# Start of the kernel: finer input loads for the first adjacency tile and the first two batch elements, with the ScalarE, VectorE and TensorE prologue reordered to match

A Trainium2 kernel in raw Bass, reviewed for correctness before it was run.

## The reference

~~~python
import numpy as np
import jax
import jax.numpy as jnp
def _softmax(x, axis=-1):
    return jax.nn.softmax(x, axis=axis)
def _gelu(x):
    return jax.nn.gelu(x, approximate=True)
def _silu(x):
    return jax.nn.silu(x)
def _sigmoid(x):
    return jax.nn.sigmoid(x)
def _layernorm(x, axis=-1, eps=1e-05):
    m = jnp.mean(x, axis=axis, keepdims=True)
    v = jnp.var(x, axis=axis, keepdims=True)
    return (x - m) / jnp.sqrt(v + eps)
def _scatter_add(tgt, idx, src, axis=0):
    return tgt.at[idx].add(src)
def _segment_sum(src, seg, n):
    return jax.ops.segment_sum(src, seg, n)
kernel_name = 'mk_adj_resnorm_d2_adj_r2_282e44'
def setup_inputs(seed: int=0):
    np.random.seed(seed)
    _w = jnp.asarray
    def _rec_inputs():
        import jax
        import jax.numpy as jnp
        _gk = jax.random.key(seed)
        x = -0.0002928 + 1 * jax.random.normal(jax.random.fold_in(_gk, 1), (8, 1024, 128), jnp.float32)
        _a = jax.random.bernoulli(jax.random.fold_in(_gk, 2), 0.00390625, (1024, 1024))
        _a = jnp.logical_or(_a, jnp.swapaxes(_a, -1, -2))
        _a = jnp.logical_or(_a, jnp.eye(1024, dtype=bool))
        _af = _a.astype(jnp.float32)
        _af = _af * jax.random.uniform(jax.random.fold_in(_gk, 3), (1024, 1024), jnp.float32, 0.05, 1)
        adj = _af
        return (x, adj)
    x, adj = _rec_inputs()
    def _L0_gnn_setup():
        import jax, jax.numpy as jnp
        import numpy as np
        N = 2048
        NFEAT, NHID, NCLASS = (128, 256, 128)
        B = 4
        def _slconv(x, adj, S, W):
            support = jnp.einsum('bnf,fh->bnh', x, W)
            weighting = adj * S
            return jnp.einsum('nm,bmh->bnh', weighting, support)
        key = jax.random.key(seed)
        ks = jax.random.split(key, 6)
        x = jax.random.normal(ks[0], (B, N, NFEAT), dtype=jnp.float32)
        adj = jax.random.uniform(ks[1], (N, N), dtype=jnp.float32)
        S = jnp.ones((N, N), dtype=jnp.float32)
        W1 = jax.random.normal(ks[2], (NFEAT, NHID), dtype=jnp.float32) / np.sqrt(NFEAT)
        W2 = jax.random.normal(ks[3], (NHID, 2 * NHID), dtype=jnp.float32) / np.sqrt(NHID)
        W3 = jax.random.normal(ks[4], (2 * NHID, NCLASS), dtype=jnp.float32) / np.sqrt(2 * NHID)
        return {'x': x, 'adj': adj, 'S': S, 'W1': W1, 'W2': W2, 'W3': W3}
    _L0_gnn_all = _L0_gnn_setup()
    _L0_gnn_in = {k: v for k, v in _L0_gnn_all.items() if k in ('W1', 'W2', 'W3')}
    del _L0_gnn_all
    def _L1_gnn_setup():
        import jax, jax.numpy as jnp
        import numpy as np
        B, T, D, H = (64, 1024, 128, 128)
        MAX_SKIP = 4
        def _lstm_last(Wih, Whh, bih, bhh, xs):
            N, _, Hd = xs.shape
            bias = bih + bhh
            def step(carry, x_t):
                h, c = carry
                g = x_t @ Wih.T + h @ Whh.T + bias
                i, f, gg, o = jnp.split(g, 4, axis=-1)
                c = jax.nn.sigmoid(f) * c + jax.nn.sigmoid(i) * jnp.tanh(gg)
                h = jax.nn.sigmoid(o) * jnp.tanh(c)
                return ((h, c), None)
            init = (jnp.zeros((N, Hd), xs.dtype), jnp.zeros((N, Hd), xs.dtype))
            (h_last, _), _ = jax.lax.scan(step, init, jnp.swapaxes(xs, 0, 1))
            return h_last
        key = jax.random.key(seed)
        ks = jax.random.split(key, 8)
        s = 0.05
        x = jax.random.normal(ks[0], (B, T, D), jnp.float32)
        adj = jax.random.uniform(ks[1], (T, T), jnp.float32) / T
        Wg0 = jax.random.normal(ks[2], (D, H), jnp.float32) * s
        bg0 = jnp.zeros((H,), jnp.float32)
        Wg1 = jax.random.normal(ks[3], (H, H), jnp.float32) * s
        bg1 = jnp.zeros((H,), jnp.float32)
        Wih = jax.random.normal(ks[4], (MAX_SKIP, 4 * H, H), jnp.float32) * s
        Whh = jax.random.normal(ks[5], (MAX_SKIP, 4 * H, H), jnp.float32) * s
        bih = jax.random.normal(ks[6], (MAX_SKIP, 4 * H), jnp.float32) * s
        bhh = jax.random.normal(ks[7], (MAX_SKIP, 4 * H), jnp.float32) * s
        return dict(x=x, adj=adj, Wg0=Wg0, bg0=bg0, Wg1=Wg1, bg1=bg1, Wih=Wih, Whh=Whh, bih=bih, bhh=bhh)
    _L1_gnn_all = _L1_gnn_setup()
    _L1_gnn_in = {k: v for k, v in _L1_gnn_all.items() if k in ('Wg0', 'bg0', 'Wg1', 'bg1', 'Wih', 'Whh', 'bih', 'bhh')}
    del _L1_gnn_all
    return {'x': x, 'adj': adj, 'L0_gnn_W1': _L0_gnn_in['W1'], 'L0_gnn_W2': _L0_gnn_in['W2'], 'L0_gnn_W3': _L0_gnn_in['W3'], 'L1_gnn_Wg0': _L1_gnn_in['Wg0'], 'L1_gnn_bg0': _L1_gnn_in['bg0'], 'L1_gnn_Wg1': _L1_gnn_in['Wg1'], 'L1_gnn_bg1': _L1_gnn_in['bg1'], 'L1_gnn_Wih': _L1_gnn_in['Wih'], 'L1_gnn_Whh': _L1_gnn_in['Whh'], 'L1_gnn_bih': _L1_gnn_in['bih'], 'L1_gnn_bhh': _L1_gnn_in['bhh']}
def reference(x, adj, L0_gnn_W1, L0_gnn_W2, L0_gnn_W3, L1_gnn_Wg0, L1_gnn_bg0, L1_gnn_Wg1, L1_gnn_bg1, L1_gnn_Wih, L1_gnn_Whh, L1_gnn_bih, L1_gnn_bhh):
    import jax
    import jax.numpy as jnp
    def _L0_gnn_ref(x, adj, S, W1, W2, W3):
        import jax, jax.numpy as jnp
        import numpy as np
        N = 2048
        NFEAT, NHID, NCLASS = (128, 256, 128)
        B = 4
        def _slconv(x, adj, S, W):
            support = jnp.einsum('bnf,fh->bnh', x, W)
            weighting = adj * S
            return jnp.einsum('nm,bmh->bnh', weighting, support)
        h = jax.nn.relu(_slconv(x, adj, S, W1))
        h = jax.nn.relu(_slconv(h, adj, S, W2))
        return _slconv(h, adj, S, W3)
    def _L1_gnn_ref(x, adj, Wg0, bg0, Wg1, bg1, Wih, Whh, bih, bhh):
        import jax, jax.numpy as jnp
        import numpy as np
        B, T, D, H = (64, 1024, 128, 128)
        MAX_SKIP = 4
        def _lstm_last(Wih, Whh, bih, bhh, xs):
            N, _, Hd = xs.shape
            bias = bih + bhh
            def step(carry, x_t):
                h, c = carry
                g = x_t @ Wih.T + h @ Whh.T + bias
                i, f, gg, o = jnp.split(g, 4, axis=-1)
                c = jax.nn.sigmoid(f) * c + jax.nn.sigmoid(i) * jnp.tanh(gg)
                h = jax.nn.sigmoid(o) * jnp.tanh(c)
                return ((h, c), None)
            init = (jnp.zeros((N, Hd), xs.dtype), jnp.zeros((N, Hd), xs.dtype))
            (h_last, _), _ = jax.lax.scan(step, init, jnp.swapaxes(xs, 0, 1))
            return h_last
        h = jax.nn.relu(jnp.einsum('ts,bsh->bth', adj, x @ Wg0 + bg0))
        h = jax.nn.relu(jnp.einsum('ts,bsh->bth', adj, h @ Wg1 + bg1))
        Bv, Tv, Hd = h.shape
        for p in range(1, MAX_SKIP + 1):
            nw = Tv // p
            wins = h[:, :nw * p, :].reshape(Bv * nw, p, Hd)
            last = _lstm_last(Wih[p - 1], Whh[p - 1], bih[p - 1], bhh[p - 1], wins)
            idx = jnp.arange(nw) * p + (p - 1)
            h = h.at[:, idx, :].set(last.reshape(Bv, nw, Hd))
        return h
    x = _layernorm(x + _L0_gnn_ref(x, adj, adj, L0_gnn_W1, L0_gnn_W2, L0_gnn_W3), axis=-1)
    x = _layernorm(x + _L1_gnn_ref(x, adj, L1_gnn_Wg0, L1_gnn_bg0, L1_gnn_Wg1, L1_gnn_bg1, L1_gnn_Wih, L1_gnn_Whh, L1_gnn_bih, L1_gnn_bhh), axis=-1)
    return x
_drawn_inputs = setup_inputs
def setup_inputs(seed=0):
    import zlib
    import numpy as np
    out = dict(_drawn_inputs(seed))
    spreads = {'L1_gnn_bg0': (0.0, 0.1), 'L1_gnn_bg1': (0.0, 0.487)}
    factors = {'L1_gnn_Whh': 8.0, 'L1_gnn_bih': 3.003, 'L1_gnn_bhh': 3.059}
    for name, (base, spread) in spreads.items():
        noise = np.random.default_rng([zlib.crc32(name.encode()), seed]).standard_normal(out[name].shape)
        drawn = base * np.exp(spread * noise) if base else spread * noise
        out[name] = jnp.asarray(drawn.astype(out[name].dtype))
    for name, factor in factors.items():
        out[name] = (out[name] * factor).astype(out[name].dtype)
    return out
~~~

## The kernel before

This version passed the check below.

Parts that the change does not touch are left out, as marked.

~~~python
from collections import namedtuple
from contextlib import ExitStack
import numpy as np
import concourse.bass as bass
import concourse.mybir as mybir
F32 = mybir.dt.float32
F32R = mybir.dt.float32r
I32 = mybir.dt.int32
ALU = mybir.AluOpType
ACT = mybir.ActivationFunctionType
P = 128
BANK = 512
BANKS = 8
HI, LO = 0, 1
EPS = 1e-5
LN_STEPS = 2 + 2 + 4 + 3
SKIPS = 4
GI, GF, GG, GO = range(4)
BLOCKS, RUNS = 4, 12
RUN, PITCH = 86, 88
PER_BLOCK = RUNS // BLOCKS
OPEN_BLOCK = PER_BLOCK * RUN
def node_order(n):
    return np.arange(n).reshape(n // BLOCKS, BLOCKS).T.reshape(n)
def build(nc, x, adj_t, w1, w2, w3, wg0, bg0, wg1, bg1, wih_t, whh_t, bih, bhh, xn, out):
    B, N, F = x.shape[0], P * x.shape[2], x.shape[3]
    H1, H2 = w1.shape[1], w2.shape[1]
    MT = N // P
    QUARTER = MT // 2
    HALVES = N // BANK
    K2, K3 = H1 // P, H2 // P
    PAIRS = B // 2
# ... lines 33 to 35 left out
    with ctx:
# ... lines 37 to 45 left out
        KB = 1024
        adj_at = place(2 * MT * N * 4)
        adj = sb("adj", [P, 2, MT, N], F32R, adj_at)
        node_at = place(8 * KB)
        node = sb("node", [P, 2, N], F32R, node_at)
        node_raw = sb("node_raw", [P, N], F32, node_at + 4 * N)
        big_at = place(32 * KB)
# ... lines 53 to 89 left out
        xb = sb("xb", [P, B, MT, F], F32, xb_at)
        xp = xb[:, B - 2:B]
        lw_raw_at = late_at - 4 * (2 * SKIPS - 1) * G4
        assert lw_raw_at >= s3t_at + 8 * KB
        lw_raw = sb("lw_raw", [P, 2 * SKIPS - 1, G4], F32, lw_raw_at)
        WIDE, NARROW = BANK + 2, 4 * RUN
# ... lines 96 to 117 left out
        OUT_BEFORE_LATE = 4
# ... lines 119 to 131 left out
        NORMS = 3 * MT
        stats = sb("stats", [P, NORMS, 6], F32)
        mv = sb("mv", [P, NORMS, 2], F32)
        took_wait = sb("took_wait", [P, 2], F32)
        newton = sb("newton", [P, 3, NORMS], F32)
        assert top[0] <= nc.sbuf_usable_end
        ps = ctx.enter_context(nc.psum_tensor("ps", [P, BANKS, BANK], F32))
        def sem(name):
            return ctx.enter_context(nc.semaphore(name))
        x_in = [sem("x0_in"), sem("x1_in")]
        warm_set = sem("warm_set")
        xp_in = sem("xp_in")
        xn_out = sem("xn_out")
        xb_in = sem("xb_in")
        x_diff = sem("x_diff")
        adj_in = [sem(f"adj_in{m}") for m in range(MT)]
        w1_in = sem("w1_in")
        w0_in = sem("w0_in")
        lw_in = sem("lw_in")
        eye_set = sem("eye_set")
        const_set = sem("const_set")
        own = sem("own")
        ln_step = sem("ln_step")
        cell_step = sem("cell_step")
        sq_done = sem("sq_done")
        sq_act = sem("sq_act")
        adj_used = sem("adj_used")
        a_mm, a_hi, a_lo = sem("a_mm"), sem("a_hi"), sem("a_lo")
        a_ln = sem("a_ln")
        b_mm, b_hi, b_lo = sem("b_mm"), sem("b_hi"), sem("b_lo")
        acc_step = sem("acc_step")
# ... lines 163 to 169 left out
        cell_done = sem("cell_done")
        tanh_done = sem("tanh_done")
        h_done = sem("h_done")
        runs_set = sem("runs_set")
        fin_mm = sem("fin_mm")
        fin_add = sem("fin_add")
        shift_set = sem("shift_set")
        out_ready = sem("out_ready")
        open_set = sem("open_set")
        out_early, out_done = sem("out_early"), sem("out_done")
        out_part = [sem("out_part0"), sem("out_part1"), sem("out_part2")]
        rows_done = [sem("rows_done0"), sem("rows_done1")]
        A3 = MT // 2
        B11, T1, T3, T2, B21, B22, T4 = range(7)
        S1, S4, S2 = range(3)
        PRE = ["adj0 left", "x0 first", "adj0 right", "x1 first", "x0 rest", "adj1 left", "adj1 right",
               "adj2 left", "adj2 right", "x1 rest", "adj3 left", "adj3 right", "adj4", "adj5", "adj6", "w1", "adj7"]
        X_FIRST, HALVED = 2, 4
        def prepared(name):
            return PRE.index(name) + 1
        def h2_names(e, half, g0, g1):
            return [f"{e} h2 {half} {g}" for g in range(g0, g1)]
        ORDER = (1, 5, 6, 3, 7, 2, 4)
        def seven(e):
            return [f"{e} P{v}" for v in ORDER]
        def w1_names(e, u0, u1):
            return [f"{e} w1 {u}" for u in range(u0, u1)]
        MM_MIDDLE = (h2_names(0, 0, 0, K3) + h2_names(0, 1, 0, 2) + ["0 s3 0"] + h2_names(0, 1, 2, K3)
                     + w1_names(1, 0, 2) + ["0 s3 1"] + w1_names(1, 2, 4))
        MM_H2 = h2_names(1, 0, 0, K3) + h2_names(1, 1, 0, 2) + ["1 s3 0"] + h2_names(1, 1, 2, K3)
        MM_TAIL = (MM_MIDDLE + seven(1)[:3] + ["flip 0 0", "flip 0 1"] + seven(1)[3:] + MM_H2
                   + ["flip 1 0", "1 s3 1", "s P1", "flip 1 1"] + seven("s")[1:] + ["back C12", "back C22", "back C11"])
        MM_TAIL_LAST = (MM_MIDDLE + seven(1) + MM_H2
                        + ["turn 0 0", "turn 1 0", "1 s3 1", "turn 0 1", "turn 1 1", "a3 first"]
                        + [f"a3 {u}" for u in range(A3)])
        PLAIN = ["0 C11", "0 C12", "0 C21", "0 C22"]
        MM_FIRST = ["x0 0", "x0 1", "x1 0", "x1 1"] + w1_names(0, 0, 4) + PLAIN + MM_TAIL
        MM_START = (["x P1", "back C21", "x P5", "x P6", "x P3", "x P7", "x P2"] + w1_names(0, 0, 2) + ["x P4"]
                    + w1_names(0, 2, 4) + seven(0))
        MM_NEXT, MM_LAST = MM_START + MM_TAIL, MM_START + MM_TAIL_LAST
# ... lines 210 to 213 left out
        C_ORDER = ("C12", "C22", "C11", "C21")
# ... lines 215 to 218 left out
        HI_TAIL = (HI_H1 + ["s raw 0 0", "s raw 0 1", "s B22"] + hi_second(1, *C_ORDER)
                   + ["s raw 1 0", "s B11", "s T1", "s T2", "s T3", "s raw 1 1", "s p1", "s B21", "s T4", "n B11",
                      "n B22", "n B21", "n T1", "n T3", "n T2", "n T4", "s C11"])
        HI_FIRST = (PRE + X_H1 + ["S2"] + h2_names(0, 0, 0, K3) + ["S3"] + h2_names(0, 1, 0, 2) + ["S4"]
                    + h2_names(0, 1, 2, K3) + HI_TAIL)
        HI_START = ["x p1", "x C12", "x C22", "x C11", "0 raw 0", "0 raw 1", "0 B11", "0 T1", "0 raw 2", "0 raw 3",
                    "x C21", "0 T2", "0 B22", "0 p1", "0 T4", "0 T3", "0 B21"]
        HI_NEXT = HI_START + hi_second(0, *C_ORDER) + HI_TAIL
        HI_LAST = (HI_START + hi_second(0, *C_ORDER) + HI_H1 + hi_second(1, *C_ORDER)
                   + ["s3 0 0", "s3 1 0", "s3 0 1", "s3 1 1", "n x"] + FROM_A11)
        LO_C = ("C12 sum", "C12", "C22 sum", "C22", "C11", "C21 sum", "C21")
# ... lines 230 to 232 left out
        LO_ONE = (["1 T1 sum", "1 B11", "0 s3t 1", "1 T2 sum", "1 T1", "1 T4 sum", "1 T2", "1 T3 sum", "1 B22", "1 q",
                   "1 T3", "1 B21", "1 T4", "1 r"] + lo_second(1, *LO_C))
        X_DIFFS = ("T1", "T2", "T3", "T4")
        LO_TAIL = LO_ONE + ["s T1 sum", "s B11", "1 s3t 1", "s T2 sum", "s T1", "s T3 sum", "s B22", "s T4 sum", "s T2",
                            "s T3", "s B21", "s q", "s T4", "n B11", "s r", "n B22", "n B21", "n T1", "n T3", "n T2",
                            "n T4", "s C12 sum", "s C22 sum", "s C21 sum"]
        BLOCK_SUMS = ["S1 sum", "S2 sum", "S3 sum", "S4 sum"]
        before_sums = X_H1.index("S1")
        LO_FIRST = (PRE + X_H1[:before_sums] + BLOCK_SUMS + X_H1[before_sums:] + ["S2"] + h2_names(0, 0, 0, K3) + ["S3"] + h2_names(0, 1, 0, 2) + ["0 s3t 0", "S4"]
                    + h2_names(0, 1, 2, K3) + LO_TAIL)
        SUMS = ["sum a11 2", "sum a11 3", "sum 0", "sum 1", "sum 2", "sum 3"]
        BACK = ("C12", "C22", "C11", "C21")
        LO_START = [f"sum {name}" for name in BACK] + ["x q", "x r", "x C12 sum", "x C12", "x C22 sum", "x C22", "x C11", "0 T1 sum", "0 B11",
                           "x C21 sum", "0 T2 sum", "0 T1", "0 T4 sum", "0 T2", "0 T3 sum", "0 B22", "x C21", "0 q",
                           "0 T3", "0 B21", "0 T4", "0 r"]
        LO_NEXT = LO_START + lo_second(0, *LO_C) + LO_TAIL
        LO_LAST = (LO_START + lo_second(0, *LO_C) + LO_ONE + ["s3 0 0", "s3 1 0", "1 s3t 1", "s3 0 1", "s3 1 1", "n x"])
        TABLES = {"mm": (MM_FIRST, MM_NEXT, MM_LAST), "hi": (HI_FIRST, HI_NEXT, HI_LAST),
# ... lines 251 to 268 left out
        OF_X = {"B11": (1, 0), "B12": (0, 0), "B21": (1, 1), "B22": (0, 1)}
        def x_block(name):
            e, v = OF_X[name]
            return xp[:, e, v * QUARTER:(v + 1) * QUARTER, :].rearrange("p t c -> p (t c)")
        def square_tile(m):
            return sx_raw[:, S4:S2 + 1, m // QUARTER, m % QUARTER, :]
        def square_half(m, half):
            return sx_raw[:, S4 + half, m // QUARTER, m % QUARTER, :]
        def left_of(m):
            return square_half(m, 0)
        def right_of(m):
            return square_half(m, 1)
        def adj_part(i, m, cols):
            if cols is square_tile:
                return adj[:, i, m, :].rearrange("p (c n) -> p c n", c=2)
            return adj[:, i, m, 0:BANK] if cols is left_of else adj[:, i, m, BANK:N]
        BANK_OF = {"x0 0": 0, "x0 1": 1, "x1 0": 2, "x1 1": 3,
                   "x a": 0, "x e": 1, "x b": 2, "x c": 3, "0 w1 0": 4, "0 w1 1": 5, "0 w1 2": 6, "0 w1 3": 7,
# ... lines 287 to 297 left out
        def c_block(e, name, part):
            n = {"C11": (0, 0), "C12": (1, 0), "C21": (0, 1), "C22": (1, 1)}[name]
            if e == "s":
                return a3_out[:, ("C21", "C22", "C12", "C11").index(name), :]
            cols = slice(n[1] * BANK, (n[1] + 1) * BANK)
            if e == "x":
                if part == "raw":
                    return (node_raw, y1_raw)[n[0]][:, cols]
                return (node, y1)[n[0]][:, part, cols]
            return y2_raw[:, n[0], cols] if part == "raw" else y2[:, part, n[0], cols]
        BLOCK = {"B11": B11, "T1": T1, "T2": T2, "B22": B22, "T3": T3, "B21": B21, "T4": T4}
# ... lines 309 to 312 left out
        PLAIN_AT = {"C11": "a", "C12": "b", "C21": "e", "C22": "c"}
        def h1_part(of, part, u, t=None):
            one, other = ((B11, T3), (B21, B22))[u // 2]
            tiles = [[P, 2]] if t is None else []
            return bass.AP(tensor=of, offset=(2 * one + part) * BANK + (u % 2 * 2 + (t or 0)) * P,
                           ap=[[7 * 2 * BANK, P], *tiles, [2 * (other - one) * BANK, 2], [1, P]])
        LW = 2 * SKIPS - 1
        B_PRE = MT
        ADDED = 7
        B_MM = 8
        GB = 6
        def splits(slot):
            return slot < B - 1
        def units_of(slot):
            return [item[:2] for item in items(slot) if not isinstance(item, Step)
                    and (item[0] in ("wg0", "wg1") or item[0] in ("adj_x", "adj_h") and item[3] == MT)]
        def unit_at(slot, name, i):
            return units_of(slot).index((name, i))
# ... lines 331 to 340 left out
        WINDOWS = {1: BANK, 2: N // 2, 3: 4 * RUN, 4: 3 * RUN}
        X, Y, Z = 0, 1, 2
# ... lines 343 to 349 left out
        FIRST = [("adj_x", 0, 0, 6), ("rowsum",), ("adj_x", 0, 6, 8), ("adj_x", 1, 0, 5), ("bias",), ("wg0", 0), ("adj_x", 1, 5, 8), ("adj_h", 0, 0, 2),
                 ("wg0", 1), ("adj_h", 0, 2, 4), ("adj_h", 1, 0, 4), ("weights",), ("adj_h", 0, 4, 8), ("adj_h", 1, 4, 8), ("split",), ("wg1", 0), ("wg1", 1)]
        SECOND = [("pair_stats",), ("adj_x", 0, 0, 8), ("adj_x", 1, 0, 4), step(Y, 1, 0), ("adj_x", 1, 4, 8), ("wg0", 0), ("wg0", 1),
                  step(Y, 1, 0, BANK), ("pair_root",), ("adj_h", 0, 0, 8), step(Y, 2, 0), ("adj_h", 1, 0, 8), ("split",), ("wg1", 0),
                  step(Y, 2, 1), ("wg1", 1)]
        SLOT = [step(Y, 1, 0), ("stats", 0, 8, 3), ("adj_x", 0, 0, 8), ("ahead",), step(X, 3, 0),
# ... lines 356 to 361 left out
        THIRD = [("adj_x", 0, 0, 8), step(Y, 1, 0), ("ahead",), step(X, 3, 0),
# ... lines 363 to 368 left out
        DRAIN = [("ahead",), ("stats", 0, 8, 3), ("adj_x", 0, 0, 8), step(Y, 1, 0), ("adj_x", 1, 0, 7),
# ... lines 370 to 373 left out
        LAST = [step(Z, 1, 0), step(Y, 2, 1, back=2), step(X, 4, 1, back=3, held=True),
# ... lines 375 to 384 left out
        SLOTS = B + 1
        OPEN_TILES = (BLOCKS - 1) * MT // BLOCKS
        LAST_PARTS = [item[1:3] for item in LAST if not isinstance(item, Step) and item[0] in ("scale", "shift")
                      and item[3] == 1]
        BY_PARTS = B - 1 - len(rows_done)
# ... lines 390 to 397 left out
        TWO_ROOTS = B - 2
        NORM_COLUMN = {B - 3: MT, B - 2: 0, B - 1: 2 * MT}
# ... lines 400 to 439 left out
        PER_SLOT = {
# ... lines 441 to 449 left out
        AHEAD = {k: [sum(f(m) for m in range(n)) for n in range(SLOTS + 1)] for k, f in PER_SLOT.items()}
        LOOP0 = 3
        TURNS = (B - 1 - LOOP0) // 2
        PER_TURN = {k: v[LOOP0 + 2] - v[LOOP0] for k, v in AHEAD.items()}
# ... lines 454 to 493 left out
        def span(u):
            return slice(0, u.n)
        def h_in(slot, back):
            return ht_last if slot - back == B - 1 else ht
# ... lines 498 to 527 left out
            return part.rearrange("q (a b s v) -> q s b a v", a=PER_BLOCK, s=2, v=PITCH)[:, odd, :, :, 0:RUN]
        def loop_slot_steps_match():
            for slot in (LOOP0, LOOP0 + 1):
                for k in range(len(steps_of(slot))):
                    assert needs(slot, k) == needs(slot + 2, k)
                    if needs(slot, k) is not None:
                        assert high_count(slot, k - needs(slot, k)) == high_count(slot + 2, k - needs(slot, k))
        loop_slot_steps_match()
        def whh(p):
            return SKIPS + p - 2
        def f32(ap):
            return ap.bitcast(F32)
        block = ctx.enter_context(nc.Block())
        @block.sync
        def _(sp):
            def load_x(j):
                sp.dma_start(xp[:, j], x[j]).then_inc(x_in[j], 16)
            for m in range(MT):
                sp.dma_start(square_tile(m), adj_t[m * P:(m + 1) * P, :].rearrange("p (c n) -> p c n", c=2)
                             ).then_inc(adj_in[m], 16)
                if m == 0:
                    load_x(0)
                    load_x(1)
                if m == 4:
                    sp.dma_start(w0_raw[:, 0:H1], w1).then_inc(w1_in, 16)
            sp.dma_start(w0_raw[:, H1:H1 + K2 * H2].rearrange("p (k g) -> p k g", k=K2),
                         w2.rearrange("(k p) g -> p k g", p=P)).then_inc(w0_in, 16)
            sp.dma_start(w0_raw[:, H1 + K2 * H2:].rearrange("p (k g) -> p k g", k=K3),
                         w3.rearrange("(k p) g -> p k g", p=P)).then_inc(w0_in, 16)
            for k, small in enumerate((wg0, wg1, bg0, bg1)):
                sp.dma_start(wg_raw[:, k, :], small).then_inc(lw_in, 16)
            sp.dma_start(lb_raw[:, 0, :], bih).then_inc(lw_in, 16)
            sp.dma_start(lb_raw[:, 1, :], bhh).then_inc(lw_in, 16)
            def load_pair(of):
                src = x[2 * of:2 * of + 2] if isinstance(of, int) else x[bass.ds(of * 2, 2)]
                sp.dma_start(xp[:], src.rearrange("b p t c -> p b t c")).then_inc(xp_in, 16)
            def store_pair(of):
                dst = xn[2 * of:2 * of + 2] if isinstance(of, int) else xn[bass.ds(of * 2, 2)]
                sp.dma_start(dst.rearrange("b p t c -> p b t c"), xp[:]).then_inc(xn_out, 16)
            sp.wait_ge(a_lo, prepared("x1 rest"))
            load_pair(1)
            sp.wait_ge(a_lo, reached("lo", 0, "n T4"))
# ... lines 570 to 587 left out
            for m in range(MT):
                sp.dma_start(adj_raw[:, m, :], adj_t[m * P:(m + 1) * P, :]).then_inc(adj_in[m], 16)
            with sp.Fori(0, OUT_BEFORE_LATE) as b:
                sp.wait_ge(out_ready, b + 2)
# ... lines 592 to 640 left out
        def _(pe):
# ... lines 642 to 652 left out
            A_BLOCK = {1: lambda i, t: adj[:, i, t, 0:BANK], 2: lambda i, t: adj[:, i, QUARTER + t, 0:BANK],
# ... lines 654 to 656 left out
            B_BLOCK = {1: "B11", 2: "B21", 3: "B22", 4: "T4", 5: "T1", 6: "T2", 7: "T3"}
            def block_product(dst, v, start, e=None):
                for t in range(QUARTER):
                    tile = slice(t * P, (t + 1) * P)
                    for a, b in ((HI, HI), (HI, LO), (LO, HI)):
                        last = pe.matmul(dst, seven_block(e, B_BLOCK[v], a)[:, tile], A_BLOCK[v](b, t),
# ... lines 663 to 665 left out
            def first_tiles():
                def hi_by_now(name):
                    pe.wait_ge(a_hi, prepared(name))
                def lo_by_now(name):
                    pe.wait_ge(a_lo, prepared(name))
                X0, X1 = (node, "x0"), (node_b, "x1")
                def term(elem, m, half, a, b):
                    of, name = elem
                    pe.matmul(bank(f"{name} {half}"), of[:, a, m * P:(m + 1) * P],
                              adj[:, b, m, half * BANK:(half + 1) * BANK],
                              start=(m == 0 and (a, b) == (HI, HI)), stop=False)
                def by_half(elem, m, half):
                    of, name = elem
                    product(bank(f"{name} {half}"), lambda i: of[:, i, m * P:(m + 1) * P],
                            lambda i: adj[:, i, m, half * BANK:(half + 1) * BANK],
                            False, True).then_inc(a_mm, 1)
                for m in range(MT):
                    names = ([f"adj{m} left", f"adj{m} right"] if m < HALVED else [f"adj{m}"] * HALVES)
                    if m == 0:
                        hi_by_now("x0 first")
                        term(X0, m, 0, HI, HI)
                        lo_by_now("adj0 left")
                        term(X0, m, 0, HI, LO)
                        hi_by_now("adj0 right")
                        term(X0, m, 1, HI, HI)
                        lo_by_now("x0 first")
                        term(X0, m, 0, LO, HI)
                        term(X0, m, 1, LO, HI)
                        lo_by_now("adj0 right")
                        term(X0, m, 1, HI, LO)
                        idle_products(IDLE[0])
                    elif m == 2:
                        lo_by_now("x0 rest")
                        for half in range(HALVES):
                            hi_by_now(names[half])
                            term(X0, m, half, HI, HI)
                            term(X0, m, half, LO, HI)
                            lo_by_now(names[half])
                            term(X0, m, half, HI, LO)
                    if m in (0, 2):
                        hi_by_now(("x1 first", "x1 rest")[m // 2])
                        for half in range(HALVES):
                            term(X1, m, half, HI, HI)
                            term(X1, m, half, HI, LO)
                        lo_by_now(("x1 first", "x1 rest")[m // 2])
                        for half in range(HALVES):
                            term(X1, m, half, LO, HI)
                        if m == 0:
                            idle_products(IDLE[1])
                    elif m < HALVED:
                        for half in range(HALVES):
                            hi_by_now(names[half])
                            for elem in (X0, X1):
                                term(elem, m, half, HI, HI)
                                term(elem, m, half, LO, HI)
                            lo_by_now(names[half])
                            for elem in (X0, X1):
                                term(elem, m, half, HI, LO)
                    elif m < MT - 1:
                        hi_by_now(names[0])
                        for elem in (X0, X1):
                            for half in range(HALVES):
                                term(elem, m, half, HI, HI)
                                term(elem, m, half, LO, HI)
                        lo_by_now(names[0])
                        for elem in (X0, X1):
                            for half in range(HALVES):
                                term(elem, m, half, HI, LO)
                    else:
                        lo_by_now(names[0])
                        for elem in (X0, X1):
                            for half in range(HALVES):
                                by_half(elem, m, half)
            def pair_products(it):
# ... lines 740 to 751 left out
                def hi_done(name):
                    pe.wait_ge(a_hi, reached("hi", it, name))
                def w1_product(e, u):
                    lo_done((("x C12", "x C22"), ("x C11", "x C21"))[e][u // 2])
                    of = y1 if e == 0 else node
                    for t in range(2):
                        nt = (2 * u + t) * P
# ... lines 759 to 799 left out
                def h2_product(e, half, g):
                    lo_done(*((f"{e} C11", f"{e} C12") if half == 0 else (f"{e} C21", f"{e} C22")))
                    cols = slice(half * BANK, (half + 1) * BANK)
                    for k in range(K2):
                        last = product(bank(f"{e} h2 {half} {g}"), lambda i: w2s[:, i, k, g * P:(g + 1) * P],
# ... lines 805 to 918 left out
            IDLE = (3, 2)
# ... lines 920 to 932 left out
            def pe_slot(slot, turn):
# ... lines 934 to 954 left out
                for item in items(slot):
# ... lines 956 to 1009 left out
                    elif item[0] == "adj_x":
# ... lines 1011 to 1015 left out
                        if slot > 0 and m0 == 0:
                            split = split_at(slot - 1) - PER_SLOT["lo"](slot - 1)
                            m0 = min(3, m1)
                            for i, j in ((HI, HI), (HI, LO), (LO, HI)):
# ... lines 1020 to 1023 left out
                                for m in range(m0):
                                    last = pe.matmul(mm_unit("adj_x", half), node[:, i, m * P:(m + 1) * P],
                                                     adj[:, j, m, half * BANK:(half + 1) * BANK],
                                                     start=(m == 0 and (i, j) == (HI, HI)), stop=False)
                        if m0 < m1:
                            last = adj_by(mm_unit("adj_x", half), lambda i, m: node[:, i, m * P:(m + 1) * P], half,
                                          m0, m1, tile_split if slot == 0 and half == 0 else None)
                        if m1 == MT:
# ... lines 1032 to 1046 left out
                    elif item[0] == "rowsum":
                        pe.wait_ge(acc_lo, 1)
                        pe.wait_ge(const_set, 1)
                        for half in range(HALVES):
                            cols = slice(half * BANK, (half + 1) * BANK)
                            parts = [adj[:, i, m, cols] for m in range(ADDED, MT) for i in (HI, LO)]
                            parts += [h0[:, HI, cols], h0[:, LO, cols]]
# ... lines 1054 to 1063 left out
                    elif item[0] == "adj_h":
# ... lines 1065 to 1067 left out
                        def h_tile_ready(m):
                            lo_reached(b_lo_of(slot, "wg0", m // 4))
                        last = adj_by(mm_unit("adj_h", half), lambda i, m: node[:, i, m * P:(m + 1) * P], half,
                                      m0, m1, h_tile_ready)
                        if m1 == MT:
                            last.then_inc(b_mm, 1)
                    elif item[0] == "wg1":
                        half = item[1]
                        bank_free("wg1", half)
                        cols = slice(half * BANK, (half + 1) * BANK)
                        hi_reached(b_lo_of(slot, "adj_h", half))
                        for i in (HI, LO):
# ... lines 1080 to 1103 left out
                                pe.wait_ge(fin_add, ahead("fin", slot, turn, n_fin - 1))
                        for t in range(t0, t1):
                            at = t // 2 * OPEN_BLOCK + t % 2 * P
                            last = pe.transpose(ps[:, GB + n_fin % 2, (t - t0) * F:(t - t0 + 1) * F],
                                                full_in(slot, back)[:, at:at + P], ident_f[:])
                        last.then_inc(fin_mm, 1)
                        n_fin += 1
            slots(pe, pe_slot)
        @block.scalar
        def _(act):
            def x_hi(batch, done):
                src = xb[:, batch:batch + 1] if isinstance(batch, int) else xb[:, bass.ds(batch, 1)]
                nc.scalar.activation(node[:, HI, :], src.rearrange("p b t c -> p (b t c)"),
                                     ACT.Copy).then_inc(done, 1)
            squares = [0]
            def square_here(m, cols):
                act.wait_ge(adj_in[m], 16)
                nc.scalar.activation(cols(m), cols(m), ACT.Square).then_inc(sq_act, 1)
                squares[0] += 1
                act.wait_ge(sq_act, squares[0])
            def adj_hi(m, cols):
                nc.scalar.activation(adj_part(HI, m, cols), cols(m), ACT.Copy).then_inc(a_hi, 1)
            def x_part_hi(dst, src):
                nc.scalar.activation(dst, src.rearrange("p t c -> p (t c)"), ACT.Copy).then_inc(a_hi, 1)
            def tile_hi(m):
                act.wait_ge(adj_in[m], 32)
                if m < MT - 1:
                    act.wait_ge(adj_used, m + 1)
                else:
                    act.wait_ge(a_mm, total_of("mm"))
                nc.scalar.activation(adj[:, HI, m, :], adj_raw[:, m, :], ACT.Copy).then_inc(b_hi, 1)
            first, rest = slice(0, X_FIRST), slice(X_FIRST, MT)
            left, right, whole = left_of, right_of, square_tile
            square_here(0, right)
            act.wait_ge(sq_done, 1)
            adj_hi(0, left)
            act.wait_ge(x_in[0], 16)
            x_part_hi(node[:, HI, 0:X_FIRST * P], xp[:, 0, first])
            adj_hi(0, right)
            act.wait_ge(x_in[1], 16)
            x_part_hi(node_b[:, HI, 0:X_FIRST * P], xp[:, 1, first])
            x_part_hi(node[:, HI, X_FIRST * P:], xp[:, 0, rest])
            square_here(1, left)
            adj_hi(1, left)
            act.wait_ge(sq_done, 2)
            adj_hi(1, right)
            square_here(2, left)
            adj_hi(2, left)
            act.wait_ge(sq_done, 3)
            adj_hi(2, right)
            x_part_hi(node_b[:, HI, X_FIRST * P:], xp[:, 1, rest])
            square_here(3, left)
            adj_hi(3, left)
            act.wait_ge(sq_done, 4)
            adj_hi(3, right)
            square_here(4, whole)
            adj_hi(4, whole)
            act.wait_ge(sq_done, 5)
            adj_hi(5, whole)
            square_here(6, whole)
            adj_hi(6, whole)
            act.wait_ge(w1_in, 16)
            nc.scalar.activation(w1s[:, HI, :], w0_raw[:, 0:H1], ACT.Copy).then_inc(a_hi, 1)
            act.wait_ge(sq_done, 6)
            adj_hi(7, whole)
            def pair(it):
                first, last_pair = (isinstance(it, int) and it == 0), (isinstance(it, int) and it == PAIRS - 1)
                names, n_hi = table("hi", it), [len(PRE) if first else 0]
                def hi_of(name, dst, src, func):
                    assert names[n_hi[0]] == name, name
                    n_hi[0] += 1
                    nc.scalar.activation(dst, src, func).then_inc(a_hi, 1)
                def mm_done(name):
                    act.wait_ge(a_mm, reached("mm", it, name))
# ... lines 1178 to 1182 left out
                def block_hi(e, name):
                    if name in ("B11", "B21", "B22"):
                        after = {"B11": "1 0", "B21": "1 1", "B22": "0 1"}[name] if e == "s" else "1" if name == "B11" else "3"
                        act.wait_ge(a_hi, reached("hi", it, f"{e} raw {after}"))
                    hi_of(f"{e} {name}", seven_block(e, name, HI), seven_block(e, name, "raw"), ACT.Copy)
                def sum_hi(e, name):
# ... lines 1189 to 1226 left out
                if first:
                    for name, unit in (("x C12", "x0 0"), ("x C22", "x0 1")):
                        mm_done(unit)
                        hi_of(name, c_block("x", name[2:], HI), bank(unit), ACT.Copy)
                    h1_hi(0)
                    h1_hi(1)
                    for name, unit in (("x C11", "x1 0"), ("x C21", "x1 1")):
                        mm_done(unit)
                        hi_of(name, c_block("x", name[2:], HI), bank(unit), ACT.Copy)
# ... lines 1236 to 1342 left out
            def act_slot(slot, turn):
# ... lines 1344 to 1347 left out
                for item in items(slot):
# ... lines 1349 to 1370 left out
                    if item[0] == "weights":
                        act.wait_ge(lw_in, 16 * 8)
                        act.wait_ge(b_lo, MT)
                        for i in range(LW):
                            nc.scalar.activation(lw[:, HI, i, :], lw_raw[:, i, :], ACT.Copy).then_inc(lw_hi, 1)
                    cols = None if len(item) == 1 else slice(item[1] * BANK, (item[1] + 1) * BANK)
                    if item[0] == "adj_x" and item[3] == MT:
                        hi_part("adj_x", item[1], z[:, HI, cols], ACT.Copy)
# ... lines 1379 to 1386 left out
                    elif item[0] == "wg0":
                        act.wait_ge(bias_add, ahead("bias", slot, turn, item[1] + 1))
                        nc.scalar.activation(node[:, HI, cols], ps[:, bank_of(slot, *item[:2]), :], ACT.Relu).then_inc(b_hi, 1)
                    elif item[0] == "adj_h" and item[3] == MT:
                        hi_part("adj_h", item[1], z[:, HI, cols], ACT.Copy)
# ... lines 1392 to 1408 left out
        def _(dve):
# ... lines 1410 to 1414 left out
            def pick(b, n):
                return slice(b, b + n) if isinstance(b, int) else bass.ds(b, n)
            def x_lo(batch, done):
                src = xb[:, batch:batch + 1] if isinstance(batch, int) else xb[:, bass.ds(batch, 1)]
                lo_part(node[:, LO, :], src.rearrange("p b t c -> p (b t c)"), node[:, HI, :], done)
            def row_stats(groups, at):
                nc.vector.memset(took_wait[:, 0:1], 0.0)
# ... lines 1422 to 1462 left out
            def scale_rows(groups, at, done):
                dve.wait_ge(ln_step, at + LN_STEPS)
                for g, rows in groups:
                    last = nc.vector.tensor_scalar(rows, rows, mv[:, g, 0:1], newton[:, 1, g:g + 1],
                                                   ALU.subtract, ALU.mult)
                last.then_inc(done, 1)
            def square_part(landed, m, cols):
                dve.wait_ge(landed, 16)
                nc.vector.tensor_tensor(cols(m), cols(m), cols(m), ALU.mult).then_inc(sq_done, 1)
            def adj_lo(m, cols):
                lo_part(adj_part(LO, m, cols), cols(m), adj_part(HI, m, cols), a_lo)
            def x_part_lo(dst, src, hi):
                lo_part(dst, src.rearrange("p t c -> p (t c)"), hi, a_lo)
            left, right, whole = left_of, right_of, square_tile
            tail = slice(X_FIRST * P, N)
            nc.vector.memset(f32(sx[:, S1, HI, 0, :]), 1.0).then_inc(warm_set, 1)
            nc.vector.memset(took_wait[:, 0:1], 0.0).then_inc(out_ready, 1)
            square_part(adj_in[0], 0, left)
            dve.wait_ge(a_hi, prepared("adj0 left"))
            adj_lo(0, left)
            dve.wait_ge(a_hi, prepared("x0 first"))
            x_part_lo(node[:, LO, 0:X_FIRST * P], xp[:, 0, 0:X_FIRST], node[:, HI, 0:X_FIRST * P])
            dve.wait_ge(a_hi, prepared("adj0 right"))
            adj_lo(0, right)
            dve.wait_ge(a_hi, prepared("x1 first"))
            x_part_lo(node_b[:, LO, 0:X_FIRST * P], xp[:, 1, 0:X_FIRST], node_b[:, HI, 0:X_FIRST * P])
            dve.wait_ge(a_hi, prepared("x0 rest"))
            x_part_lo(node[:, LO, tail], xp[:, 0, X_FIRST:], node[:, HI, tail])
            for m in range(1, HALVED):
                square_part(adj_in[m], m, right)
                dve.wait_ge(a_hi, prepared(f"adj{m} left"))
                adj_lo(m, left)
                dve.wait_ge(a_hi, prepared(f"adj{m} right"))
                adj_lo(m, right)
                if m == 2:
                    dve.wait_ge(a_hi, prepared("x1 rest"))
                    x_part_lo(node_b[:, LO, tail], xp[:, 1, X_FIRST:], node_b[:, HI, tail])
            square_part(adj_in[5], 5, whole)
            for m in (4, 5):
                dve.wait_ge(a_hi, prepared(f"adj{m}"))
                adj_lo(m, whole)
            square_part(adj_in[7], 7, whole)
            dve.wait_ge(a_hi, prepared("adj6"))
            adj_lo(6, whole)
            dve.wait_ge(a_hi, prepared("w1"))
            lo_part(w1s[:, LO, :], w0_raw[:, 0:H1], w1s[:, HI, :], a_lo)
            dve.wait_ge(a_hi, prepared("adj7"))
            adj_lo(7, whole)
            def pair(it):
                first, last_pair = (isinstance(it, int) and it == 0), (isinstance(it, int) and it == PAIRS - 1)
                names, n_lo = table("lo", it), [len(PRE) if first else 0]
                def counted(name):
                    assert names[n_lo[0]] == name, name
                    n_lo[0] += 1
                def hi_done(name):
                    dve.wait_ge(a_hi, reached("hi", it, name))
                def mm_done(name):
                    dve.wait_ge(a_mm, reached("mm", it, name))
# ... lines 1521 to 1606 left out
                if first:
                    for name, unit in (("C12", "x0 0"), ("C22", "x0 1")):
                        hi_done(f"x {name}")
                        counted(f"x {name}")
                        lo_part(c_block("x", name, LO), bank(unit), c_block("x", name, HI), a_lo)
                    h1_lo(0)
                    h1_lo(1)
                    for name, unit in (("C11", "x1 0"), ("C21", "x1 1")):
                        hi_done(f"x {name}")
                        counted(f"x {name}")
# ... lines 1617 to 1755 left out
            def last_sums():
                def own_at(name):
                    return total_of("lo") + SUMS.index(name) + 1
                dve.wait_ge(a_hi, reached("hi", PAIRS - 1, "from a11 1"))
                dve.wait_ge(xp_in, (PAIRS - 1) * 32 + 16)
                def rows_of(u):
# ... lines 1762 to 1799 left out
            for m in range(MT):
                for n in range(1 if m == 0 else m + 2, min(m + 3, ADDED)):
                    dve.wait_ge(adj_in[n], 32)
                    if n > 1:
                        dve.wait_ge(acc_step, n - 1)
# ... lines 1805 to 1981 left out
def kernel(x, adj, L0_gnn_W1, L0_gnn_W2, L0_gnn_W3, L1_gnn_Wg0, L1_gnn_bg0, L1_gnn_Wg1, L1_gnn_bg1,
# ... lines 1983 to 2000 left out
    for name, a in host.items():
        a = np.ascontiguousarray(a)
        arrays[f"in_{name}"] = a
        args.append(nc.dram_tensor(f"in_{name}", a.shape, mybir.dt.from_np(a.dtype), kind="ExternalInput").ap())
    out = nc.dram_tensor("out_0", (b, P, n // P, f), F32, kind="ExternalOutput").ap()
    xn = nc.dram_tensor("xn", (b - 2, P, n // P, f), F32, kind="Internal").ap()
# ... lines 2007 to 2010 left out
~~~

## The change

The change aims to start the first products sooner. Adjacency tile 0 is loaded as two column halves, and each of the first two `x` elements as its first two tiles and then the rest, so that the engines can begin on small pieces. The high and low parts of `x0 first` are now made before `adj0 left`, and `PRE` and the TensorE waits follow that order. A new semaphore, `adj_right_in`, covers the right half of tile 0, and the later pieces of `x` are awaited at 32 on `x_in`.

~~~diff
--- before.py
+++ after.py
@@ -143,8 +143,9 @@
         xp_in = sem("xp_in")
         xn_out = sem("xn_out")
         xb_in = sem("xb_in")
         x_diff = sem("x_diff")
+        adj_right_in = sem("adj_right_in")
         adj_in = [sem(f"adj_in{m}") for m in range(MT)]
         w1_in = sem("w1_in")
         w0_in = sem("w0_in")
         lw_in = sem("lw_in")
@@ -181,9 +182,9 @@
         rows_done = [sem("rows_done0"), sem("rows_done1")]
         A3 = MT // 2
         B11, T1, T3, T2, B21, B22, T4 = range(7)
         S1, S4, S2 = range(3)
-        PRE = ["adj0 left", "x0 first", "adj0 right", "x1 first", "x0 rest", "adj1 left", "adj1 right",
+        PRE = ["x0 first", "adj0 left", "adj0 right", "x1 first", "x0 rest", "adj1 left", "adj1 right",
                "adj2 left", "adj2 right", "x1 rest", "adj3 left", "adj3 right", "adj4", "adj5", "adj6", "w1", "adj7"]
         X_FIRST, HALVED = 2, 4
         def prepared(name):
             return PRE.index(name) + 1
@@ -539,16 +540,20 @@
             return ap.bitcast(F32)
         block = ctx.enter_context(nc.Block())
         @block.sync
         def _(sp):
-            def load_x(j):
-                sp.dma_start(xp[:, j], x[j]).then_inc(x_in[j], 16)
-            for m in range(MT):
+            def load_x(j, tiles):
+                sp.dma_start(xp[:, j, tiles], x[j][:, tiles]).then_inc(x_in[j], 16)
+            sp.dma_start(left_of(0), adj_t[0:P, 0:BANK]).then_inc(adj_in[0], 16)
+            load_x(0, slice(0, X_FIRST))
+            sp.dma_start(right_of(0), adj_t[0:P, BANK:N]).then_inc(adj_right_in, 16)
+            load_x(1, slice(0, X_FIRST))
+            load_x(0, slice(X_FIRST, MT))
+            for m in range(1, MT):
                 sp.dma_start(square_tile(m), adj_t[m * P:(m + 1) * P, :].rearrange("p (c n) -> p c n", c=2)
                              ).then_inc(adj_in[m], 16)
-                if m == 0:
-                    load_x(0)
-                    load_x(1)
+                if m == 1:
+                    load_x(1, slice(X_FIRST, MT))
                 if m == 4:
                     sp.dma_start(w0_raw[:, 0:H1], w1).then_inc(w1_in, 16)
             sp.dma_start(w0_raw[:, H1:H1 + K2 * H2].rearrange("p (k g) -> p k g", k=K2),
                          w2.rearrange("(k p) g -> p k g", p=P)).then_inc(w0_in, 16)
@@ -681,15 +686,14 @@
                             False, True).then_inc(a_mm, 1)
                 for m in range(MT):
                     names = ([f"adj{m} left", f"adj{m} right"] if m < HALVED else [f"adj{m}"] * HALVES)
                     if m == 0:
-                        hi_by_now("x0 first")
+                        hi_by_now("adj0 left")
                         term(X0, m, 0, HI, HI)
                         lo_by_now("adj0 left")
                         term(X0, m, 0, HI, LO)
                         hi_by_now("adj0 right")
                         term(X0, m, 1, HI, HI)
-                        lo_by_now("x0 first")
                         term(X0, m, 0, LO, HI)
                         term(X0, m, 1, LO, HI)
                         lo_by_now("adj0 right")
                         term(X0, m, 1, HI, LO)
@@ -1115,10 +1119,10 @@
                 src = xb[:, batch:batch + 1] if isinstance(batch, int) else xb[:, bass.ds(batch, 1)]
                 nc.scalar.activation(node[:, HI, :], src.rearrange("p b t c -> p (b t c)"),
                                      ACT.Copy).then_inc(done, 1)
             squares = [0]
-            def square_here(m, cols):
-                act.wait_ge(adj_in[m], 16)
+            def square_here(m, cols, landed=None):
+                act.wait_ge(landed or adj_in[m], 16)
                 nc.scalar.activation(cols(m), cols(m), ACT.Square).then_inc(sq_act, 1)
                 squares[0] += 1
                 act.wait_ge(sq_act, squares[0])
             def adj_hi(m, cols):
@@ -1133,16 +1137,17 @@
                     act.wait_ge(a_mm, total_of("mm"))
                 nc.scalar.activation(adj[:, HI, m, :], adj_raw[:, m, :], ACT.Copy).then_inc(b_hi, 1)
             first, rest = slice(0, X_FIRST), slice(X_FIRST, MT)
             left, right, whole = left_of, right_of, square_tile
-            square_here(0, right)
+            act.wait_ge(x_in[0], 16)
+            x_part_hi(node[:, HI, 0:X_FIRST * P], xp[:, 0, first])
             act.wait_ge(sq_done, 1)
             adj_hi(0, left)
-            act.wait_ge(x_in[0], 16)
-            x_part_hi(node[:, HI, 0:X_FIRST * P], xp[:, 0, first])
+            square_here(0, right, adj_right_in)
             adj_hi(0, right)
             act.wait_ge(x_in[1], 16)
             x_part_hi(node_b[:, HI, 0:X_FIRST * P], xp[:, 1, first])
+            act.wait_ge(x_in[0], 32)
             x_part_hi(node[:, HI, X_FIRST * P:], xp[:, 0, rest])
             square_here(1, left)
             adj_hi(1, left)
             act.wait_ge(sq_done, 2)
@@ -1150,8 +1155,9 @@
             square_here(2, left)
             adj_hi(2, left)
             act.wait_ge(sq_done, 3)
             adj_hi(2, right)
+            act.wait_ge(x_in[1], 32)
             x_part_hi(node_b[:, HI, X_FIRST * P:], xp[:, 1, rest])
             square_here(3, left)
             adj_hi(3, left)
             act.wait_ge(sq_done, 4)
@@ -1477,12 +1483,12 @@
             tail = slice(X_FIRST * P, N)
             nc.vector.memset(f32(sx[:, S1, HI, 0, :]), 1.0).then_inc(warm_set, 1)
             nc.vector.memset(took_wait[:, 0:1], 0.0).then_inc(out_ready, 1)
             square_part(adj_in[0], 0, left)
+            dve.wait_ge(a_hi, prepared("x0 first"))
+            x_part_lo(node[:, LO, 0:X_FIRST * P], xp[:, 0, 0:X_FIRST], node[:, HI, 0:X_FIRST * P])
             dve.wait_ge(a_hi, prepared("adj0 left"))
             adj_lo(0, left)
-            dve.wait_ge(a_hi, prepared("x0 first"))
-            x_part_lo(node[:, LO, 0:X_FIRST * P], xp[:, 0, 0:X_FIRST], node[:, HI, 0:X_FIRST * P])
             dve.wait_ge(a_hi, prepared("adj0 right"))
             adj_lo(0, right)
             dve.wait_ge(a_hi, prepared("x1 first"))
             x_part_lo(node_b[:, LO, 0:X_FIRST * P], xp[:, 1, 0:X_FIRST], node_b[:, HI, 0:X_FIRST * P])
~~~

## The check

The check is the build for the chip, then a run in the instruction-level simulator with its race detector on. The run must end, and the outputs must be finite and agree with the reference within bounds. The ways it can end:

A. it passes
B. a data race: two accesses to the same memory (SBUF, PSUM or DRAM) that nothing orders, a PSUM bank conflict among them
C. a semaphore race: a wait that different increments can meet, or an increment or clear that is not ordered with a wait and can change what the wait sees
D. deadlock or hang: instructions wait on each other for ever, whether the build finds the cycle, the simulator stops, or the run times out
E. NaN or inf turns up in an output or on the way
F. wrong values: finite, but they differ from the reference by more than the check allows
G. a read of memory that was never written or still holds another tile's data, or an access out of bounds
H. the build refuses the kernel: no space, an operand or instruction that the hardware rules do not allow, or a check of the builder such as low-precision accumulation
I. the chip stops the program with an error

## The review, before the run

**Order tables.** `PRE` now begins `x0 first`, `adj0 left`, `adj0 right`, `x1 first`, `x0 rest`.
- ScalarE increments `a_hi` in exactly that order: `x_part_hi` on `node`, `adj_hi(0, left)`, `adj_hi(0, right)`, `x_part_hi` on `node_b`, then the rest of `x0`.
- VectorE increments `a_lo` in the same order.
- The table length and every later index are unchanged, so `prepared("x1 rest")` is still 10 and the `load_pair(1)` guard still holds.

**TensorE, m == 0.**
- `hi_by_now("adj0 left")` is `a_hi >= 2`, which now also implies `x0 first`.
- `lo_by_now("adj0 left")` is `a_lo >= 2`, which covers the low part of `x0 first`. Dropping the separate wait before the `LO, HI` terms is therefore safe.
- The `HI, HI` term still comes first in each bank and carries `start`. The set of accumulated terms is the same.

**Deadlock.**
- VectorE squares `adj0 left` on `adj_in[0]` alone, then waits for `a_hi >= 1`.
- ScalarE reaches that count after `x_in[0]` and only then waits for `sq_done >= 1`. There is no cycle.
- The SP queue issues all these loads without a wait.

**Adjacency tile 0.**
- The left half increments `adj_in[0]` by 16. The later `adj_raw` load brings it to 32, as `tile_hi` expects.
- The right half has its own `adj_right_in`, awaited at 16 by `square_here(0, right, adj_right_in)`.
- VectorE reads the right half only after `a_hi` reaches `adj0 right`, so it is ordered through ScalarE.
- `left_of(0)` and `right_of(0)` are `[P, 512]`, matching `adj_t[0:P, 0:BANK]` and `adj_t[0:P, BANK:N]`.

**Shapes of the x pieces.** `xp[:, j, tiles]` and `x[j][:, tiles]` are both `[P, 2, F]` or `[P, 6, F]`. Together the pieces cover all eight tiles, so nothing is left unwritten.

**`x_in[0]` and `x_in[1]`.** This place deserves the least trust. Before the change each semaphore had one load and one wait at 16. Now `load_x(0, slice(0, X_FIRST))` and `load_x(0, slice(X_FIRST, MT))` both run `.then_inc(x_in[j], 16)`.
- Between them SP issues only the right half of `adj0` and the first piece of `x1`, with no `wait_ge`. Both loads can be in flight on one semaphore.
- ScalarE's first instruction is `act.wait_ge(x_in[0], 16)`, and it then reads `xp[:, 0, first]`.
- The value 16 is meant to be the first load's full increment. It can equally be, say, 10 from the first load and 6 from the second.
- The Trainium skill's "DMA: Bandwidth & Descriptors" page says that a DMA's 16 is collected from engines that finish independently. It also says that two in-flight DMAs on one semaphore let a wait pass before the first has landed. Sharing the SP queue does not order their completion.
- `x_in[1]` is the same: `load_x(1, slice(0, X_FIRST))` and `load_x(1, slice(X_FIRST, MT))` are both outstanding around `act.wait_ge(x_in[1], 16)`.
- The waits at 32 are sound, because 32 is the sum of both loads. Only the waits at 16 are ambiguous.

The surrounding code avoids this pattern. There is one `adj_in` per tile, and `w1_in` is separate from `w0_in`. Where a visible wait covers a group of loads, it asks for the total, as in `act.wait_ge(lw_in, 16 * 8)`. Reuse of `adj_in[m]` at 32 comes from a much later load.

The only way this passes is a detector that treats loads issued on one queue as completing in order. In that case the data would also be right, because the first load is issued first.

**Numerics and space.** No arithmetic changes, no SBUF or PSUM is added, and only one more semaphore is taken.

A 0.17, B 0.05, C 0.72, D 0.02, E 0.005, F 0.01, G 0.01, H 0.01, I 0.005

Forecast: C

## The result

The version failed with a semaphore race.

~~~text
SemaphoreRace: Activation (I-4982) waits for semaphore $100 x0_in >= 16, which can be met by SP (I-126) (incremented it to 16) and also by SP (I-129) (incremented it to 32): on hardware the wait may pass after either.
~~~

## The repair

A later version passed the same check. Against the failing version:

~~~diff
--- before.py
+++ after.py
@@ -139,18 +139,19 @@
         def sem(name):
             return ctx.enter_context(nc.semaphore(name))
         x_in = [sem("x0_in"), sem("x1_in")]
         warm_set = sem("warm_set")
         xp_in = sem("xp_in")
         xn_out = sem("xn_out")
         xb_in = sem("xb_in")
         x_diff = sem("x_diff")
         adj_right_in = sem("adj_right_in")
+        x_rest_in = [sem("x0_rest_in"), sem("x1_rest_in")]
         adj_in = [sem(f"adj_in{m}") for m in range(MT)]
         w1_in = sem("w1_in")
         w0_in = sem("w0_in")
         lw_in = sem("lw_in")
         eye_set = sem("eye_set")
         const_set = sem("const_set")
         own = sem("own")
         ln_step = sem("ln_step")
         cell_step = sem("cell_step")
@@ -535,30 +536,30 @@
                         assert high_count(slot, k - needs(slot, k)) == high_count(slot + 2, k - needs(slot, k))
         loop_slot_steps_match()
         def whh(p):
             return SKIPS + p - 2
         def f32(ap):
             return ap.bitcast(F32)
         block = ctx.enter_context(nc.Block())
         @block.sync
         def _(sp):
-            def load_x(j, tiles):
-                sp.dma_start(xp[:, j, tiles], x[j][:, tiles]).then_inc(x_in[j], 16)
+            def load_x(j, tiles, landed):
+                sp.dma_start(xp[:, j, tiles], x[j][:, tiles]).then_inc(landed, 16)
             sp.dma_start(left_of(0), adj_t[0:P, 0:BANK]).then_inc(adj_in[0], 16)
-            load_x(0, slice(0, X_FIRST))
+            load_x(0, slice(0, X_FIRST), x_in[0])
             sp.dma_start(right_of(0), adj_t[0:P, BANK:N]).then_inc(adj_right_in, 16)
-            load_x(1, slice(0, X_FIRST))
-            load_x(0, slice(X_FIRST, MT))
+            load_x(1, slice(0, X_FIRST), x_in[1])
+            load_x(0, slice(X_FIRST, MT), x_rest_in[0])
             for m in range(1, MT):
                 sp.dma_start(square_tile(m), adj_t[m * P:(m + 1) * P, :].rearrange("p (c n) -> p c n", c=2)
                              ).then_inc(adj_in[m], 16)
                 if m == 1:
-                    load_x(1, slice(X_FIRST, MT))
+                    load_x(1, slice(X_FIRST, MT), x_rest_in[1])
                 if m == 4:
                     sp.dma_start(w0_raw[:, 0:H1], w1).then_inc(w1_in, 16)
             sp.dma_start(w0_raw[:, H1:H1 + K2 * H2].rearrange("p (k g) -> p k g", k=K2),
                          w2.rearrange("(k p) g -> p k g", p=P)).then_inc(w0_in, 16)
             sp.dma_start(w0_raw[:, H1 + K2 * H2:].rearrange("p (k g) -> p k g", k=K3),
                          w3.rearrange("(k p) g -> p k g", p=P)).then_inc(w0_in, 16)
             for k, small in enumerate((wg0, wg1, bg0, bg1)):
                 sp.dma_start(wg_raw[:, k, :], small).then_inc(lw_in, 16)
             sp.dma_start(lb_raw[:, 0, :], bih).then_inc(lw_in, 16)
@@ -1140,29 +1141,29 @@
             left, right, whole = left_of, right_of, square_tile
             act.wait_ge(x_in[0], 16)
             x_part_hi(node[:, HI, 0:X_FIRST * P], xp[:, 0, first])
             act.wait_ge(sq_done, 1)
             adj_hi(0, left)
             square_here(0, right, adj_right_in)
             adj_hi(0, right)
             act.wait_ge(x_in[1], 16)
             x_part_hi(node_b[:, HI, 0:X_FIRST * P], xp[:, 1, first])
-            act.wait_ge(x_in[0], 32)
+            act.wait_ge(x_rest_in[0], 16)
             x_part_hi(node[:, HI, X_FIRST * P:], xp[:, 0, rest])
             square_here(1, left)
             adj_hi(1, left)
             act.wait_ge(sq_done, 2)
             adj_hi(1, right)
             square_here(2, left)
             adj_hi(2, left)
             act.wait_ge(sq_done, 3)
             adj_hi(2, right)
-            act.wait_ge(x_in[1], 32)
+            act.wait_ge(x_rest_in[1], 16)
             x_part_hi(node_b[:, HI, X_FIRST * P:], xp[:, 1, rest])
             square_here(3, left)
             adj_hi(3, left)
             act.wait_ge(sq_done, 4)
             adj_hi(3, right)
             square_here(4, whole)
             adj_hi(4, whole)
             act.wait_ge(sq_done, 5)
             adj_hi(5, whole)
~~~

## Which parts matter

Each of these was run through the same check:

- only the part of the repair at lines 148 to 148 (from `adj_in = [sem(f"adj_in{m}") for m in range(MT)]`) of the failing version: failed with a semaphore race, as before
- the repair without its part at lines 1149 to 1149 (from `act.wait_ge(x_in[0], 32)`) of the failing version: deadlocked ("DeadlockException: Deadlock detected! / simulate(): machine quiescent with 53 timeline(s) still parked — deadlock: /   core 0 I-148: parked on SemWait { wait: SyncWait { sync_type: semaphore, id: 131, ant_name: Some("a_lo"), wait_mode: sem_ge_imm, wait_value: Some(10), wait_reg: None }, receive_overhead_ns: 0 }")
- the repair without its part at lines 1159 to 1159 (from `act.wait_ge(x_in[1], 32)`) of the failing version: deadlocked ("DeadlockException: Deadlock detected! / simulate(): machine quiescent with 64 timeline(s) still parked — deadlock: /   core 0 I-148: parked on SemWait { wait: SyncWait { sync_type: semaphore, id: 131, ant_name: Some("a_lo"), wait_mode: sem_ge_imm, wait_value: Some(10), wait_reg: None }, receive_overhead_ns: 0 }")

## Why

**The fault.** The change split each `x` load in two and left both pieces on one semaphore. `load_x` ends in `.then_inc(x_in[j], 16)`, and SP now calls `load_x(0, slice(0, X_FIRST))` and, three DMAs later, `load_x(0, slice(X_FIRST, MT))`. Between those calls stand only two more DMA starts and no `wait_ge`. Both loads can therefore be outstanding together, and `x0_in` runs from 0 to 32.

ScalarE's first step of the prologue is `act.wait_ge(x_in[0], 16)`, followed by the read of `xp[:, 0, first]`. The wait is meant to stand for the first piece, but 16 is half of a shared total, and nothing ties it to that piece. Increments from both loads can make up the count.

The tool names both loads. SP (I-126) took `x0_in` to 16, SP (I-129) took it to 32, and the Activation wait for 16 may pass after either. The two numbers are three apart, as are the first and second `load_x(0, ...)` calls among the DMAs in the code.

Before the change each `x_in[j]` had a single load of 16, so the same value was exact.

**The repair.** `x_rest_in` gives each second piece its own semaphore, and `load_x` takes the semaphore as an argument. `x_in[0]` and `x_in[1]` again receive one increment of 16 each, which makes the waits at 16 exact. The waits before the two `rest` reads become `x_rest_in[0]` and `x_rest_in[1]` at 16. This cures the fault: each wait now names the one load whose bytes are read next.

The runs of parts show how the lines depend on each other:
- The declaration of `x_rest_in` alone fails with the same race. The allocation removes nothing.
- Without the change at `act.wait_ge(x_in[0], 32)`, the run deadlocks. That wait stands in ScalarE's code before the activation for `x0 rest`. `x_in[0]` now ends at 16, so ScalarE never passes and `a_hi` stays at 4. VectorE waits for `prepared("x0 rest")`, which is 5, and `a_lo` stays at 4. The printed waiter wants `a_lo` at 10, which is `prepared("x1 rest")`.
- Without the change at `act.wait_ge(x_in[1], 32)`, the same happens later. ScalarE stops before the `x1 rest` activation with `a_hi` at 9. VectorE needs 10, and `a_lo` stops at 9, one short of the printed 10.

These deadlocks come from the half-applied repair. The failing version itself reported only the race.

The repair leaves the rest of the change as it was: the new `PRE` order, the TensorE waits, the column halves of tile 0 and `adj_right_in`. None of it is part of the fault.

**Not settled.** The message names only `x0_in`. `x_in[1]` has the same shape, with two loads, a wait at 16 and no SP wait between the loads. Whether the checker objects to it alone was not run. The printed line does not say which engine owns I-148. Both SP's guard of `load_pair(1)` and a TensorE wait use `a_lo` at 10.

## On a chip

It could do harm on a chip. The Trainium skill's "DMA: Bandwidth & Descriptors" page says that a DMA's 16 is collected from engines that finish independently, and that early completions of a second load sharing the semaphore can let the wait pass while part of the first is still stale. ScalarE could then build the high part of `x0 first` from bytes of `xp` that have not landed; no run on a chip is shown.

## The review in hindsight

The review was right. The deciding step was to count every increment on `x_in[0]` after the split against the wait at 16, and to look for an SP wait between the two loads. It wrote that "Both loads can be in flight on one semaphore" and that the 16 could be "10 from the first load and 6 from the second". It also separated the sound waits at 32 from the ambiguous ones at 16, and the tool's message concerns a wait at 16.

One sentence is too loose. Speaking of a detector that accepts loads of one queue as ordered, it said that "the data would also be right, because the first load is issued first". That holds in a simulator that completes loads in that order. By the same skill page the review cited, issue order does not fix completion order on the chip.

## What to carry to other kernels

When one load is split into pieces that are awaited separately, give each piece its own semaphore. With two loads in flight on one semaphore, only a wait for the full total is exact; a wait for part of it names no particular load. When a load moves to a new semaphore, move every wait on its old running total as well: leaving one wait at 32 on a semaphore that now ends at 16 deadlocked the run.
